# A change to a kernel

A Trainium2 kernel in Tile for eight cores. Each change is traced through the code before it is run; then its result is given, and at the end why.

## The inputs

From the reference program:

~~~python
kernel_name = 'mk_macaron_d1_jaxref_r8_359144'
~~~

The reference program's inputs, by name, type and shape, before any split over the cores:

~~~text
L0_attn_x: bfloat16 [2, 1024, 128]
L0_attn_Wq: bfloat16 [16, 128, 64]
L0_attn_Wk: bfloat16 [16, 128, 64]
L0_attn_Wv: bfloat16 [16, 128, 64]
L0_attn_Wo: bfloat16 [1024, 128]
L0_attn_gamma: bfloat16 [128]
L0_attn_beta: bfloat16 [128]
L0_ffn_shared_w1: bfloat16 [512, 128]
L0_ffn_shared_b1: bfloat16 [512]
L0_ffn_shared_w2: bfloat16 [128, 512]
L0_ffn_shared_b2: bfloat16 [128]
L0_ffn_router_w: bfloat16 [8, 128]
L0_ffn_router_b: bfloat16 [8]
L0_ffn_spec_w1: bfloat16 [8, 512, 128]
L0_ffn_spec_b1: bfloat16 [8, 512]
L0_ffn_spec_w2: bfloat16 [8, 128, 512]
L0_ffn_spec_b2: bfloat16 [8, 128]
~~~

## The kernel

This version passes the check below.

~~~python
from contextlib import ExitStack
from concourse import mybir, bass
F32 = mybir.dt.float32
BF = mybir.dt.bfloat16
U32 = mybir.dt.uint32
AF = mybir.ActivationFunctionType
OP = mybir.AluOpType
ENG = mybir.EngineType
GROUPS = [list(range(8))]
ALL = ("core_a", "core_b", "hbm")
def input_shard_spec():
    return {
        "L0_attn_x": (None, ALL, None),
        "L0_attn_Wq": (ALL, None, None),
        "L0_attn_Wk": (ALL, None, None),
        "L0_attn_Wv": (ALL, None, None),
        "L0_attn_Wo": (ALL, None),
    }
def kernel(tc, ins, outs):
    nc = tc.nc
    PS = bass.MemoryType.PSUM
    with (
        tc.tile_pool(name="const", bufs=1) as cp,
        tc.tile_pool(name="hbuf", bufs=7) as hp,
        tc.tile_pool(name="pbuf", bufs=4) as pp,
        tc.tile_pool(name="ps", bufs=2, space=PS) as ps_s,
        tc.tile_pool(name="pw", bufs=2, space=PS) as ps_w,
        tc.tile_pool(name="po", bufs=2, space=PS) as ps_o,
        tc.manual_schedule(engines={ENG.PE, ENG.Activation, ENG.DVE, ENG.Pool, ENG.SP}),
    ):
        Kernel(nc, tc, ins, outs, cp, hp, pp, ps_s, ps_w, ps_o).run()
class Kernel:
    def __init__(self, nc, tc, ins, outs, cp, hp, pp, ps_s, ps_w, ps_o):
        self.nc, self.tc, self.ins, self.out = nc, tc, ins, outs[0]
        self.cp, self.hp, self.pp, self.ps_s, self.ps_w, self.ps_o = cp, hp, pp, ps_s, ps_w, ps_o
        self.uid = 0
    def T(self, shape, dt, name):
        self.uid += 1
        return self.cp.tile(shape, dt, name=f"{name}_{self.uid}")
    def loads(self):
        nc, ins, T = self.nc, self.ins, self.T
        self.x0 = T([128, 2, 128], BF, "x0")
        nc.sync.dma_start(out=self.x0[:], in_=ins["L0_attn_x"].rearrange("b p d -> p b d"))
        w1_e, w2_e = ins["L0_ffn_spec_w1"], ins["L0_ffn_spec_w2"]
        self.w1raw, self.w2 = [None] * 9, [None] * 9
        def tr1(lo, hi):
            t = T([128, (hi - lo) * 512], BF, "w1T")
            nc.sync.dma_start_transpose(out=t[:], in_=w1_e[lo - 1 : hi - 1].rearrange("e f d -> (e f) d"))
            for e in range(lo, hi):
                self.w1raw[e] = t[:, (e - lo) * 512 : (e - lo + 1) * 512]
        def tr2(lo, hi):
            t = T([128, 4, (hi - lo) * 128], BF, "w2T")
            nc.sync.dma_start_transpose(out=t[:], in_=w2_e[lo - 1 : hi - 1].rearrange("e d f -> (e d) f"))
            for e in range(lo, hi):
                self.w2[e] = t[:, :, (e - lo) * 128 : (e - lo + 1) * 128]
        self.w1p = T([128, 9, 512], BF, "w1p")
        self.rw = T([8, 128], BF, "rw")
        self.rb = T([8, 1], BF, "rb")
        self.zero = T([128, 512], BF, "zero")
        nc.vector.memset(self.zero[:], 0.0)
        self.b2 = T([128, 128], BF, "b2")
        nc.vector.memset(self.b2[:], 0.0)
        tr1(1, 3)
        tr1(3, 5)
        nc.scalar.dma_start(out=self.rw[:], in_=ins["L0_ffn_router_w"][:, :])
        nc.scalar.dma_start(out=self.rb[:], in_=ins["L0_ffn_router_b"].rearrange("(e o) -> e o", o=1))
        tr1(5, 7)
        tr1(7, 9)
        tr2(1, 5)
        tr2(5, 7)
        tr2(7, 9)
        self.w1n, self.w2n = T([128, 4, 128], BF, "w1n"), T([128, 512], BF, "w2n")
        self.w2[0] = T([128, 4, 128], BF, "w2s")
        self.wq, self.wk, self.wv = (T([128, 2, 64], BF, n) for n in ("wq", "wk", "wv"))
        self.wo = T([128, 128], BF, "wo")
        nc.sync.dma_start(out=self.wq[:], in_=ins["L0_attn_Wq"].rearrange("h d e -> d h e"))
        nc.sync.dma_start(out=self.wk[:], in_=ins["L0_attn_Wk"].rearrange("h d e -> d h e"))
        nc.sync.dma_start(out=self.wv[:], in_=ins["L0_attn_Wv"].rearrange("h d e -> d h e"))
        nc.sync.dma_start(out=self.wo[:], in_=ins["L0_attn_Wo"][:, :])
        self.gam, self.bet = T([128, 128], BF, "gam"), T([128, 128], BF, "bet")
        nc.sync.dma_start(out=self.gam[:], in_=ins["L0_attn_gamma"].rearrange("(o d) -> o d", o=1).to_broadcast([128, 128]))
        nc.sync.dma_start(out=self.bet[:], in_=ins["L0_attn_beta"].rearrange("(o d) -> o d", o=1).to_broadcast([128, 128]))
    def consts(self):
        nc, ins, T = self.nc, self.ins, self.T
        self.ident = T([128, 128], BF, "ident")
        nc.vector.memset(self.ident[:], 0.0)
        self.amat = T([128, 128], BF, "amat")
        nc.vector.memset(self.amat[:], 0.0)
        self.mhalf = T([128, 2], F32, "mhalf")
        nc.vector.memset(self.mhalf[:], -0.5)
        self.vaug = [T([128, 8, 2, 65], BF, f"vaug{b}") for b in range(2)]
        self.xnb = [T([128, 128], BF, f"xnb{b}") for b in range(2)]
        self.combp = [T([128, 128], BF, f"combp{b}") for b in range(2)]
        for b in range(2):
            nc.vector.memset(self.xnb[b][:, 127:128], 1.0)
            nc.vector.memset(self.combp[b][:], 0.0)
            nc.vector.memset(self.combp[b][:, 8:9], 1.0)
        i = self.ident[:]
        a = self.amat[:]
        nc.gpsimd.affine_select(out=a, in_=a, pattern=[[0, 128]], compare_op=OP.not_equal, fill=-1.0, base=-127, channel_multiplier=1)
        nc.gpsimd.affine_select(out=a, in_=a, pattern=[[-1, 128]], compare_op=OP.not_equal, fill=1.0, base=0, channel_multiplier=1)
        nc.gpsimd.affine_select(out=i, in_=i, pattern=[[-1, 128]], compare_op=OP.not_equal, fill=1.0, base=0, channel_multiplier=1)
        self.tri = T([128, 128], BF, "tri")
        nc.vector.memset(self.tri[:], 0.0)
        nc.gpsimd.affine_select(out=self.tri[:], in_=self.tri[:], pattern=[[1, 128]], compare_op=OP.is_ge, fill=-1e30, base=0, channel_multiplier=-1)
        nc.gpsimd.dma_start(out=self.w1p[127:128, 0, :], in_=ins["L0_ffn_shared_b1"].rearrange("(o f) -> o f", o=1))
        nc.gpsimd.dma_start(out=self.w1p[127:128, 1:9, :], in_=ins["L0_ffn_spec_b1"].rearrange("(o e) f -> o e f", o=1))
        self.negi = T([128, 128], BF, "negi")
        nc.vector.memset(self.negi[:], 0.0)
        self.iota8 = T([128, 2, 2, 8], F32, "iota8")
        for b in range(2):
            nc.vector.memset(self.vaug[b][:, :, :, 64:65], 1.0)
        nc.vector.memset(self.osend[0][:, 128:130], 0.0)
        self.rhl = T([8, 2, 128], BF, "rhl")
        nc.vector.memset(self.rhl[:, 1, 127:128], 0.0)
        warm = T([128, 1], F32, "warm")
        nc.scalar.activation(warm[:], self.mhalf[:, 0:1], AF.Gelu_apprx_tanh)
    def late_consts(self):
        nc, ins = self.nc, self.ins
        nc.gpsimd.dma_start(out=self.w1n[:], in_=ins["L0_ffn_shared_w1"].rearrange("(p c) d -> p c d", c=4))
        nc.gpsimd.dma_start(out=self.w2n[:], in_=ins["L0_ffn_shared_w2"][:, :])
        n = self.negi[:]
        nc.gpsimd.affine_select(out=n, in_=n, pattern=[[-1, 128]], compare_op=OP.not_equal, fill=-1.0, base=0, channel_multiplier=1)
        nc.gpsimd.iota(self.iota8[:], pattern=[[0, 4], [1, 8]], base=0, channel_multiplier=0, allow_small_or_imprecise_dtypes=True)
        nc.gpsimd.dma_start(out=self.b2[0:8, :], in_=ins["L0_ffn_spec_b2"][:, :])
        nc.gpsimd.dma_start(out=self.b2[8:9, :], in_=ins["L0_ffn_shared_b2"].rearrange("(o d) -> o d", o=1))
    def prep_shared(self, on_act):
        nc = self.nc
        pw = self.ps_w.tile([128, 512], F32, name="pw", tag="w")
        for c in range(4):
            out = pw[0:127, :].rearrange("d (p c) -> d c p", c=4)[:, c, :]
            nc.tensor.matmul(out, lhsT=self.w1n[:, c, 0:127], rhs=self.ident[:], start=True, stop=False)
            nc.tensor.matmul(out, lhsT=self.w1n[:, c, 127:128].to_broadcast([128, 127]), rhs=self.negi[:], start=False, stop=True)
        (nc.scalar.copy if on_act else nc.vector.tensor_copy)(self.w1p[0:127, 0, :], pw[0:127, :])
    def prep_shared2(self, on_act):
        nc = self.nc
        pt = self.ps_w.tile([128, 4, 128], BF, name="pt4", tag="w")
        for c in range(4):
            nc.tensor.transpose(pt[:, c, :], self.w2n[:, c * 128 : (c + 1) * 128], self.ident[:])
        (nc.scalar.copy if on_act else nc.vector.tensor_copy)(self.w2[0][:], pt[:])
    def router(self):
        nc = self.nc
        nc.scalar.copy(self.rhl[:, 0, 0:127], self.rw[:, 0:127])
        nc.scalar.copy(self.rhl[:, 0, 127:128], self.rb[:])
        nc.scalar.mul(self.rhl[:, 1, 0:127], self.rw[:, 127:128].to_broadcast([8, 127]), -1.0)
    def router_T(self):
        nc, T, rhl = self.nc, self.T, self.rhl
        prt = self.ps_w.tile([128, 2, 8], BF, name="prt", tag="w")
        for k in range(2):
            nc.tensor.transpose(prt[:, k, :], rhl[:, k, :], self.ident[0:8, 0:8])
        self.rT = T([128, 2, 8], BF, "rT")
        nc.vector.tensor_copy(self.rT[:], prt[:])
    def rstd(self, srcs, eps):
        nc, T = self.nc, self.T
        n = len(srcs)
        mv = T([128, n, 2], F32, "mv")
        for i, s in enumerate(srcs):
            st = T([128, 6], F32, "st")
            nc.vector.bn_stats(st[:], s)
            nc.vector.bn_aggr(mv[:, i, :], st[:])
        return self.rs(mv, n, eps)
    def rs(self, mv, n, eps):
        nc, T = self.nc, self.T
        rs = T([128, n], F32, "rs")
        ve = T([128, n], F32, "ve")
        nc.vector.tensor_scalar_add(ve[:], mv[:, :, 1], eps)
        nc.gpsimd.tensor_tensor(rs[:], ve[:], self.mhalf[:, 0:n], op=OP.pow)
        return [(mv[:, i, 0:1], rs[:, i : i + 1]) for i in range(n)]
    def normal(self, out, src, m):
        self.nc.vector.tensor_scalar(out, src, m[0], m[1], op0=OP.subtract, op1=OP.mult)
    def transposed(self, src, out):
        pt = self.ps_w.tile([128, 128], BF, name="pt", tag="w")
        self.nc.tensor.transpose(pt[:], src, self.ident[:])
        self.nc.vector.tensor_copy(out, pt[:])
    def logits(self, xnT, n, between=None, tag="w"):
        nc, T = self.nc, self.T
        pl = (self.ps_s if tag == "s" else self.ps_w).tile([128, n, 8], F32, name="pl", tag=tag)
        m8 = T([128, n, 8], F32, "m8")
        for i in range(n):
            for k in range(2):
                nc.tensor.matmul(pl[:, i, :], lhsT=xnT[i][:], rhs=self.rT[:, k, :], start=(k == 0), stop=(k == 1))
        lg = T([128, n, 8], F32, "lg")
        nc.vector.tensor_copy(lg[:], pl[:])
        if between:
            between()
        for i in range(n):
            nc.vector.max(m8[:, i, :], lg[:, i, :])
        df = T([128, n], F32, "df")
        nc.vector.tensor_tensor(df[:], m8[:, :, 0], m8[:, :, 1], op=OP.subtract)
        return lg, m8, df
    def top2(self, lg, m8, df, n, between=None):
        nc, T = self.nc, self.T
        th, ix = T([128, n], F32, "th"), T([128, n, 8], U32, "ix")
        nc.scalar.activation(th[:], df[:], AF.Tanh, scale=0.5)
        for i in range(n):
            nc.vector.max_index(ix[:, i, :], m8[:, i, :], lg[:, i, :])
        if between:
            between()
        ixf = T([128, n, 2], F32, "ixf")
        nc.vector.tensor_copy(ixf[:], ix[:, :, 0:2])
        eq = T([128, n, 2, 8], F32, "eq")
        wide = ixf[:].rearrange("p n (k o) -> p n k o", o=1).to_broadcast([128, n, 2, 8])
        nc.vector.tensor_tensor(eq[:], self.iota8[:, 0:n], wide, op=OP.is_equal)
        return th, eq
    def gate_weights(self, th, eq, n, halves, rows=True):
        nc, T = self.nc, self.T
        gw = T([128, n, 2], F32, "gw")
        nc.vector.tensor_scalar(gw[:, :, 0], th[:], 0.25, 0.25, op0=OP.mult, op1=OP.add)
        nc.vector.tensor_scalar(gw[:, :, 1], th[:], -0.25, 0.25, op0=OP.mult, op1=OP.add)
        wide = gw[:].rearrange("p n (k o) -> p n k o", o=1).to_broadcast([128, n, 2, 8])
        nc.vector.tensor_tensor(eq[:], eq[:], wide, op=OP.mult)
        return self.gate_rows(self.gate_sum(eq, n), halves) if rows else None
    def gate_sum(self, eq, n):
        comb = self.T([128, n, 8], F32, "comb")
        self.nc.vector.tensor_tensor(comb[:], eq[:, :, 0, :], eq[:, :, 1, :], op=OP.add)
        return comb
    def gate_rows(self, comb, halves):
        nc = self.nc
        for i, b in enumerate(halves):
            nc.vector.tensor_copy(self.combp[b][:, 0:8], comb[:, i, :])
        return {b: comb[:, i, :] for i, b in enumerate(halves)}
    def gate_transposes(self, halves):
        nc = self.nc
        out = {}
        for b in halves:
            cT = self.T([128, 128], BF, "cT")
            self.transposed(self.combp[b][:], cT[:])
            out[b] = cT
        return out
    def warm(self, n, tag="s"):
        if n:
            pz = {"s": self.ps_s, "w": self.ps_w, "o": self.ps_o}[tag].tile([128, 512], F32, name="pz", tag=tag)
            for _ in range(n):
                self.nc.tensor.matmul(pz[:], lhsT=self.zero[:, 0:128], rhs=self.zero[:], start=True, stop=True)
    def prep(self, e, on_act, tag="w"):
        nc = self.nc
        pw = (self.ps_w if tag == "w" else self.ps_o).tile([128, 512], F32, name="pw", tag=tag)
        nc.tensor.matmul(pw[:], lhsT=self.amat[:], rhs=self.w1raw[e], start=True, stop=True)
        if on_act:
            nc.scalar.copy(self.w1p[0:127, e, :], pw[0:127, :])
        else:
            nc.vector.tensor_copy(self.w1p[0:127, e, :], pw[0:127, :])
    def up(self, es, xnT, n):
        ph = self.ps_s.tile([128, 4 * len(es), n], F32, name="ph", tag="s")
        for k, e in enumerate(es):
            for c in range(4):
                self.nc.tensor.matmul(ph[:, 4 * k + c, :], lhsT=self.w1p[:, e, c * 128 : (c + 1) * 128], rhs=xnT, start=True, stop=True)
        return ph
    def gelu(self, ph, es, n):
        hb = self.hp.tile([128, 4 * len(es), n], BF, name="hb", tag="h")
        self.nc.scalar.activation(hb[:], ph[:], AF.Gelu_apprx_tanh)
        return hb
    def down(self, hb, es, b, cT, tag="o"):
        nc = self.nc
        py = (self.ps_w if tag == "w" else self.ps_o).tile([128, len(es), 128], F32, name="py", tag=tag)
        for k, e in enumerate(es):
            for c in range(4):
                nc.tensor.matmul(py[:, k, :], lhsT=hb[:, 4 * k + c, :], rhs=self.w2[e][:, c, :], start=(c == 0), stop=(c == 3 and e > 0))
            if e == 0:
                nc.tensor.matmul(py[:, k, :], lhsT=cT[b][:], rhs=self.b2[:], start=False, stop=True)
        return py
    def add_up(self, py, es, b, comb, src, acc, last, join=8):
        nc = self.nc
        for k, e in enumerate(es):
            if e == 0:
                nc.vector.scalar_tensor_tensor(last, py[:, k, :], 0.5, acc[0], op0=OP.mult, op1=OP.add)
                continue
            gate, a = comb[b][:, e - 1 : e], acc[0 if e == join + 2 else 1 - e % 2]
            if e == 2:
                nc.vector.tensor_scalar(a, py[:, k, :], gate, None, op0=OP.mult)
            else:
                nc.vector.scalar_tensor_tensor(a, py[:, k, :], gate, src if e == 1 else a, op0=OP.mult, op1=OP.add)
            if e == join:
                nc.vector.tensor_tensor(acc[0], acc[0], acc[1], op=OP.add)
    def ffn1(self, open_collective):
        T, es = self.T, self.EXPERTS
        src = {b: self.x0[:, b, :] for b in range(2)}
        xnT = [T([128, 128], BF, "xnT1") for _ in range(2)]
        up = lambda b, k: self.up(es[k], xnT[b][:], 128)
        self.warm(6)
        ms = [self.rstd([src[b]], 1e-5)[0] for b in range(2)]
        self.late_consts()
        self.router()
        h, cT, py = {}, {}, {}
        def up1(b, k):
            h[b, k] = self.gelu(up(b, k), es[k], 128)
        self.normal(self.xnb[0][:, 0:127], src[0][:, 0:127], ms[0])
        self.prep(1, True)
        self.prep(2, True, "o")
        self.router_T()
        self.normal(self.xnb[1][:, 0:127], src[1][:, 0:127], ms[1])
        self.transposed(self.xnb[0][:], xnT[0][:])
        self.prep(3, False, "o")
        up1(0, 0)
        self.transposed(self.xnb[1][:], xnT[1][:])
        self.prep(4, False)
        lm = self.logits(xnT, 2, lambda: self.prep(5, True, "o"))
        self.prep(6, False)
        up1(0, 1)
        self.prep(7, True, "o")
        self.prep(8, False)
        ph02 = up(0, 2)
        te = self.top2(*lm, 2)
        h[0, 2] = self.gelu(ph02, es[2], 128)
        comb = self.gate_weights(*te, 2, [0, 1])
        self.nc.gpsimd.tensor_scalar(self.b2[0:8, :], self.b2[0:8, :], 2.0, None, op0=OP.mult)
        self.cc = open_collective()
        acc = T([128, 2, 128], F32, "x1")
        acc2 = T([128, 2, 128], F32, "x1e")
        self.x1 = {b: acc[:, b, :] for b in range(2)}
        def mm(b, k):
            py[b, k] = self.down(h[b, k], es[k], b, cT)
        def add(b, k):
            self.add_up(py[b, k], es[k], b, comb, src[b], (self.x1[b], acc2[:, b, :]), self.x1[b])
        up1(0, 3)
        self.prep_shared(False)
        mm(0, 0)
        add(0, 0)
        up1(1, 0)
        self.prep_shared2(False)
        mm(0, 1)
        add(0, 1)
        up1(0, 4)
        mm(0, 2)
        add(0, 2)
        cT.update(self.gate_transposes([0, 1]))
        mm(0, 3)
        add(0, 3)
        up1(1, 1)
        mm(0, 4)
        add(0, 4)
        up1(1, 2)
        m = self.rstd([self.x1[0]], 1e-5)[0]
        mm(1, 0)
        add(1, 0)
        up1(1, 3)
        self.ln2(0, m)
        mm(1, 1)
        self.ln2_send(0)
        up1(1, 4)
        self.load_table(AF.Exp)
        add(1, 1)
        for k in (2, 3, 4):
            mm(1, k)
            add(1, k)
        self.warm(1)
    def load_table(self, func):
        self.nc.scalar.activation(self.T([128, 1], F32, "tab")[:], self.mhalf[:, 0:1], func)
    def ln2(self, b, m):
        self.xn2[b] = self.T([128, 128], BF, "xn2")
        self.normal(self.xn2[b][:], self.x1[b], m)
    def ln2_send(self, b):
        s = self.T([128, 128], BF, "xsend")
        self.transposed(self.xn2[b][:], s[:])
        n = self.cc.remote_dma_broadcast_einops(self.xa[b][:], s[:], remote_sem=self.cc.sems[b], repeat="R p f -> S p R f")
        self.cc.wait_inc(self.cc.sems[b], n, acquire=[self.xa[b][:]])
    def qkv(self, b, half, what, on_act=False, tag="w"):
        nc = self.nc
        xT = self.xa[b][:].rearrange("p r t -> p (r t)")
        sl = slice(half * 512, (half + 1) * 512)
        copy = nc.scalar.copy if on_act else nc.vector.tensor_copy
        pool = self.ps_w if tag == "w" else self.ps_o
        if what != "v":
            w, out = (self.wq, self.qT[b]) if what == "q" else (self.wk, self.kT[b])
            pq = pool.tile([128, 4, 128], F32, name="pq", tag=tag)
            nc.tensor.matmul(pq[:], lhsT=w[:].rearrange("p h e -> p (h e)"), rhs=xT[:, sl], start=True, stop=True)
            for lo, hi in ((0, 2), (2, 4)) if (b, half, what) == (0, 0, "k") else ((0, 4),):
                copy(out[:, half * 4 + lo : half * 4 + hi, :], pq[:, lo:hi, :])
        else:
            pv = pool.tile([128, 4, 128], F32, name="pv", tag=tag)
            for i in range(4):
                t0 = half * 4 + i
                nc.tensor.matmul(pv[:, i, :], lhsT=xT[:, t0 * 128 : (t0 + 1) * 128], rhs=self.wv[:].rearrange("p h e -> p (h e)"), start=True, stop=True)
            copy(self.vaug[b][:, half * 4 : half * 4 + 4, :, 0:64], pv[:].rearrange("p i (h e) -> p i h e", h=2))
    def scores(self, b, u, on_pe):
        nc = self.nc
        s = self.ps_s.tile([128, 2, 4, 128], F32, name="s", tag="s")
        for k, (j, i) in enumerate(u):
            last = not (on_pe and i == j)
            for h in range(2):
                hs = slice(h * 64, (h + 1) * 64)
                nc.tensor.matmul(s[:, h, k, :], lhsT=self.kT[b][hs, i, :], rhs=self.qT[b][hs, j, :], start=True, stop=last)
            if not last:
                for h in range(2):
                    nc.tensor.matmul(s[:, h, k, :], lhsT=self.ident[:], rhs=self.tri[:], start=False, stop=True)
        return s
    def probs(self, u, s, on_pe):
        nc = self.nc
        p = self.pp.tile([128, 2, 4, 128], BF, name="p", tag="P")
        nc.scalar.activation(p[:], s[:], AF.Exp, scale=0.125)
        for k, (j, i) in enumerate(u):
            if i == j and not on_pe:
                d = p[:, :, k, :]
                nc.gpsimd.affine_select(out=d, in_=d, pattern=[[0, 2], [1, 128]], compare_op=OP.is_ge, fill=0.0, base=0, channel_multiplier=-1)
        return p
    def av(self, b, u, p):
        nc, done = self.nc, []
        for k, (j, i) in enumerate(u):
            g = self.group(b, j)
            if (b, g) not in self.o:
                self.o[b, g] = self.ps_o.tile([128, len(g), 2, 65], F32, name="o", tag="o")
            for h in range(2):
                first, last = (g[0], 0, 0) == (j, i, h), (g[-1], g[-1], 1) == (j, i, h)
                nc.tensor.matmul(self.o[b, g][:, j - g[0], h, :], lhsT=p[:, h, k, :], rhs=self.vaug[b][:, i, h, :], start=first, stop=last)
            if last:
                done.append(g)
        return done
    def group(self, b, j):
        return (j,) if b == 1 and j >= 6 else (j - j % 2, j - j % 2 + 1)
    def norm(self, b, g):
        nc, o, n = self.nc, self.o.pop((b, g)), len(g)
        rz = self.rz[:, b, g[0] : g[0] + n]
        nc.vector.reciprocal(rz, o[:, :, :, 64])
        ob = self.T([128, n, 2, 64], BF, "ob")
        nc.vector.tensor_tensor(ob[:], o[:, :, :, 0:64], rz.rearrange("p a (h o) -> p a h o", o=1).to_broadcast([128, n, 2, 64]), op=OP.mult)
        return ob
    def turn(self, g, ob, on_act=False):
        nc, n = self.nc, len(g)
        pt = self.ps_w.tile([128, n, 128], BF, name="pto", tag="w")
        for k in range(n):
            nc.tensor.transpose(pt[:, k, :], ob[:, k].rearrange("p h e -> p (h e)"), self.ident[:])
        oT = self.T([128, n, 128], BF, "oT")
        (nc.scalar.copy if on_act else nc.vector.tensor_copy)(oT[:], pt[:])
        return oT
    def project(self, b, g, oT, on_act=False):
        nc, n = self.nc, len(g)
        py = self.ps_w.tile([128, n, 128], F32, name="pyo", tag="w")
        for k in range(n):
            nc.tensor.matmul(py[:, k, :], lhsT=oT[:, k, :], rhs=self.wo[:], start=True, stop=True)
        (nc.scalar.copy if on_act else nc.vector.tensor_copy)(self.ysend[b][:, g[0] : g[0] + n, :], py[:])
    def send_y(self, b):
        n = self.cc.remote_dma_broadcast_einops(self.yr[b][:], self.ysend[b][:], remote_sem=self.cc.sems[2 + b], rearrange="R P S F -> S P R F")
        self.cc.wait_inc(self.cc.sems[2 + b], n, acquire=[self.yr[b][:]])
    UNITS = [[(j, i) for j in range(8) for i in range(j + 1)][k : k + 4] for k in range(0, 36, 4)]
    def attention(self, fillers, pe_masks):
        units = [(b, u) for b in range(2) for u in self.UNITS]
        n = len(units)
        self.o = {}
        S = {0: self.scores(*units[0], False)}
        P = {}
        later = []
        behind = 0
        for i in range(n - 1):
            P[i] = self.probs(units[i][1], S[i], i >= pe_masks)
            S[i + 1] = self.scores(*units[i + 1], i + 1 >= pe_masks)
            for due in [x for x in later if x[0] <= i]:
                due[1]()
                later.remove(due)
            for f in fillers.get(i, []):
                f()
            while behind < n - 3 and behind + (1 if behind >= pe_masks - 1 else 2) <= i:
                b, u = units[behind]
                for g in self.av(b, u, P[behind]):
                    self.after_group(b, g, i, later)
                behind += 1
        p = self.probs(units[n - 1][1], S[n - 1], True)
        assert behind == n - 3 and len(later) == 1 and units[n - 1][0] == 1
        P[n - 1] = p
        return later[0][1], [lambda k=k: self.av(1, units[k][1], P[k]) for k in range(n - 3, n)]
    def after_group(self, b, g, i, later):
        cell = {}
        ob = self.norm(b, g)
        def one():
            cell["oT"] = self.turn(g, ob)
        def two():
            self.project(b, g, cell["oT"], b == 1 and g[0] == 4)
        soon = g[0] == 6 or b == 1 and g[0] >= 4
        later += [(i + 1 if soon else i + 2, one), (i + 2 if soon else i + 3, two)]
    def ysum(self, b, tag="w"):
        nc = self.nc
        py = (self.ps_s if tag == "s" else self.ps_w).tile([128, 128], F32, name="pys", tag=tag)
        nc.tensor.matmul(py[:], lhsT=self.ident[:], rhs=self.xn2[b][:], start=True, stop=False)
        for r in range(8):
            nc.tensor.matmul(py[:], lhsT=self.ident[:], rhs=self.yr[b][:, r, :], start=False, stop=(r == 7))
        return py
    def ln3_start(self, y):
        self.mv3 = self.T([128, 1, 2], F32, "mv")
        st = self.T([128, 6], F32, "st")
        self.nc.vector.bn_stats(st[:], y[:])
        self.nc.vector.bn_aggr(self.mv3[:, 0, :], st[:])
    def ln3(self, b, y):
        nc, T = self.nc, self.T
        (self.m3,) = self.rs(self.mv3, 1, 1e-3)
        self.yn = T([128, 128], F32, "yn")
        nc.vector.scalar_tensor_tensor(self.yn[:], y[:], self.m3[0], self.gam[:], op0=OP.subtract, op1=OP.mult)
    def ln3_end(self, b):
        nc, T = self.nc, self.T
        self.x2[b] = T([128, 128], F32, "x2")
        nc.vector.scalar_tensor_tensor(self.x2[b][:], self.yn[:], self.m3[1], self.x1b[b][:], op0=OP.mult, op1=OP.add)
    def ln4_start(self, b, between=None):
        self.mv4 = self.T([128, 1, 2], F32, "mv")
        st = self.T([128, 6], F32, "st")
        self.nc.vector.bn_stats(st[:], self.x2[b][:])
        if between:
            between()
        self.nc.vector.bn_aggr(self.mv4[:, 0, :], st[:])
    def ln4(self, b):
        (self.m4,) = self.rs(self.mv4, 1, 1e-5)
    def ln4_end(self, b):
        self.normal(self.xnb[b][:, 0:127], self.x2[b][:, 0:127], self.m4)
    def ln4_T(self, b):
        self.xnT2[b] = self.T([128, 128], BF, "xnT2")
        self.transposed(self.xnb[b][:], self.xnT2[b][:])
    def in_range(self):
        nc, T = self.nc, self.T
        rz = self.rz[:].rearrange("p b j h -> p (b j h)")
        c, e = T([128, 32], F32, "c"), T([128, 32], F32, "e")
        nc.vector.tensor_scalar(c[:], rz, 1e-20, 1e20, op0=OP.max, op1=OP.min)
        nc.vector.tensor_tensor(e[:], c[:], rz, op=OP.is_equal)
        nc.vector.tensor_reduce(self.osend[0][:, 128:129], e[:], axis=mybir.AxisListType.X, op=OP.min)
    def all_in_range(self):
        nc, T = self.nc, self.T
        f = T([128, 1], BF, "f")
        nc.vector.tensor_reduce(f[:], self.orec[0][:, :, 128], axis=mybir.AxisListType.X, op=OP.min)
        pf = self.ps_w.tile([1, 1], F32, name="pf", tag="w")
        nc.tensor.matmul(pf[:], lhsT=f[:], rhs=self.combp[0][:, 8:9], start=True, stop=True)
        cnt = T([1, 1], mybir.dt.int32, "cnt")
        nc.vector.tensor_copy(cnt[:], pf[:])
        return cnt
    def guarded_attention(self, b, amask):
        nc, T = self.nc, self.T
        for j in range(8):
            g = (j,)
            o = self.o[b, g] = self.ps_o.tile([128, 1, 2, 65], F32, name="o", tag="o")
            for h in range(2):
                hs = slice(h * 64, (h + 1) * 64)
                s = self.ps_s.tile([128, 8, 128], F32, name="s", tag="s")
                for i in range(0, j + 1, 4):
                    k = min(i + 4, j + 1)
                    nc.tensor.matmul(s[:, i:k, :], lhsT=self.qT[b][hs, j, :], rhs=self.kT[b][hs, i:k, :], start=True, stop=True)
                nc.vector.tensor_tensor(s[:, j, :], s[:, j, :], amask[:], op=OP.add)
                m = self.hp.tile([128, 2], F32, name="m", tag="m")
                nc.vector.tensor_reduce(m[:, 0:1], s[:, 0 : j + 1, :], axis=mybir.AxisListType.XY, op=OP.max)
                nc.vector.tensor_scalar(m[:, 1:2], m[:, 0:1], -0.125, None, op0=OP.mult)
                p = self.pp.tile([128, 8, 128], BF, name="pg", tag="P")
                nc.scalar.activation(p[:, 0 : j + 1, :], s[:, 0 : j + 1, :], AF.Exp, scale=0.125, bias=m[:, 1:2])
                pt = self.ps_w.tile([128, 8, 128], BF, name="ptg", tag="w")
                for i in range(j + 1):
                    nc.tensor.transpose(pt[:, i, :], p[:, i, :], self.ident[:])
                pT = self.pp.tile([128, 8, 128], BF, name="pTg", tag="P")
                nc.vector.tensor_copy(pT[:, 0 : j + 1, :], pt[:, 0 : j + 1, :])
                for i in range(j + 1):
                    nc.tensor.matmul(o[:, 0, h, :], lhsT=pT[:, i, :], rhs=self.vaug[b][:, i, h, :], start=(h == 0 and i == 0), stop=(h == 1 and i == j))
            self.project(b, g, self.turn(g, self.norm(b, g)))
    def again(self, shared):
        nc, tc = self.nc, self.tc
        amask = self.T([128, 128], F32, "amask")
        nc.gpsimd.memset(amask[:], 0.0)
        nc.gpsimd.affine_select(out=amask[:], in_=amask[:], pattern=[[-1, 128]], compare_op=OP.is_ge, fill=-3e38, base=0, channel_multiplier=1)
        for b in range(2):
            self.guarded_attention(b, amask)
        with tc.collective(replica_groups=GROUPS, shared_outs=shared, sems=6) as self.cc:
            for b in range(2):
                self.send_y(b)
            for b in range(2):
                y = self.ysum(b)
                self.ln3_start(y)
                self.ln3(b, y)
                self.ln3_end(b)
                self.ln4_start(b)
                self.ln4(b)
                self.ln4_end(b)
                self.ln4_T(b)
                self.gates(b)
                self.ffn2(b, {k: self.up(self.EXPERTS[k], self.xnT2[b][:], 128) for k in range(2)}, {}, {})
                self.finish(b)
    def finish(self, b):
        nc, osend = self.nc, self.osend[b]
        pattern = "R p f -> S p R f" if b == 0 else "R (q t) f -> S q R t f"
        n = self.cc.remote_dma_broadcast_einops(self.orec[b][:], osend[:], remote_sem=self.cc.sems[4 + b], repeat=pattern, sizes=None if b == 0 else {"t": 2})
        self.cc.wait_inc(self.cc.sems[4 + b], n, acquire=[self.orec[b][:]])
        if b == 0:
            nc.sync.dma_start(out=self.out[0].rearrange("(r p) d -> p r d", p=128), in_=self.orec[0][:, :, 0:128])
        else:
            nc.sync.dma_start(out=self.out[1].rearrange("(r q t) d -> q r (t d)", q=64, t=2), in_=self.orec[1][:].rearrange("q r t d -> q r (t d)"))
    def gates_start(self, b):
        self.de = self.top2(*self.logits([self.xnT2[b]], 1), 1)
    def gates_end(self, b):
        self.comb[b] = self.gate_weights(*self.de, 1, [b])[b]
    def gates(self, b):
        self.gates_start(b)
        self.gates_end(b)
    def ffn2(self, b, ph, mid, post):
        acc, es = [self.T([128, 128], F32, "x3")[:] for _ in range(2)], self.EXPERTS
        cT, hb = {}, {}
        for k in range(5):
            if k not in hb:
                hb[k] = self.gelu(ph[k], es[k], 128)
            if k + 2 < 5:
                ph[k + 2] = self.up(es[k + 2], self.xnT2[b][:], 128)
            if k == 2 and mid:
                for i in (3, 4):
                    hb[i] = self.gelu(ph[i], es[i], 128)
            if k == 1:
                cT = self.gate_transposes([b])
            py = self.down(hb[k], es[k], b, cT)
            for f in mid.get(k, []):
                f()
            self.add_up(py, es[k], b, self.comb, self.x2[b][:], acc, self.osend[b][:, 0:128])
            for f in post.get(k, []):
                f()
    def tail(self, up):
        E, x2 = self.EXPERTS, self.x2
        ph, hb, py, cT, ix = {}, {}, {}, {}, {}
        acc = [[self.T([128, 128], F32, "x3")[:] for _ in range(2)] for _ in range(2)]
        def U(b, k):
            ph[b, k] = up(b, k)
        def G(b, k):
            hb[b, k] = self.gelu(ph[b, k], E[k], 128)
        def D(b, k):
            py[b, k] = self.down(hb[b, k], E[k], b, cT, "w" if (5 * b + k) % 3 == 2 else "o")
        def A(b, k, *which):
            for w in which or range(len(E[k])):
                self.add_up(py[b, k][:, w : w + 1, :], E[k][w : w + 1], b, self.comb, x2[b][:], acc[b], self.osend[b][:, 0:128], 6)
        def cT_(b):
            cT.update(self.gate_transposes([b]))
        lm = self.logits([self.xnT2[0]], 1)
        U(0, 0)
        y = self.ysum(1)
        U(0, 1)
        G(0, 0)
        de = self.top2(*lm, 1)
        self.ln3_start(y)
        self.ln3(1, y)
        self.gate_weights(*de, 1, [0], False)
        G(0, 1)
        self.ln3_end(1)
        rows = self.gate_sum(de[1], 1)
        self.ln4_start(1, lambda: self.comb.update(self.gate_rows(rows, [0])))
        self.ln4(1)
        U(0, 2)
        D(0, 0)
        G(0, 2)
        U(0, 3)
        cT_(0)
        A(0, 0)
        D(0, 1)
        G(0, 3)
        self.ln4_end(1)
        U(0, 4)
        D(0, 2)
        G(0, 4)
        A(0, 1)
        self.ln4_T(1)
        D(0, 3)
        lm = self.logits([self.xnT2[1]], 1, lambda: A(0, 2, 0), "s")
        U(1, 0)
        G(1, 0)
        D(0, 4)
        U(1, 1)
        de = self.top2(*lm, 1, lambda: A(0, 2, 1))
        self.gate_weights(*de, 1, [1], False)
        G(1, 1)
        A(0, 3, 0)
        self.comb.update(self.gate_rows(self.gate_sum(de[1], 1), [1]))
        A(0, 3, 1)
        A(0, 4)
        self.finish(0)
        U(1, 2)
        G(1, 2)
        D(1, 0)
        U(1, 3)
        A(1, 0)
        G(1, 3)
        D(1, 1)
        U(1, 4)
        cT_(1)
        G(1, 4)
        A(1, 1)
        for k in (2, 3, 4):
            D(1, k)
            A(1, k)
    EXPERTS = ([1, 2], [3, 4], [5, 6], [7, 8], [0])
    def run(self):
        T, tc = self.T, self.tc
        two = lambda shape, dt, name: [T(shape, dt, name + str(b)) for b in range(2)]
        self.xn2, self.x1b, self.x2, self.xnT2, self.comb = ({} for _ in range(5))
        self.xa, self.yr, self.orec, self.ysend = (two([128, 8, 128], BF, n) for n in ("xa", "yr", "orec", "ysend"))
        self.orec[1] = T([64, 8, 2, 128], BF, "orec1")
        self.orec[0] = T([128, 8, 130], BF, "orec0")
        self.qT, self.kT = two([128, 8, 128], BF, "qT"), two([128, 8, 128], BF, "kT")
        self.rz = T([128, 2, 8, 2], F32, "rz")
        self.osend = [T([128, 130], BF, "osend0"), T([128, 128], BF, "osend1")]
        self.loads()
        self.consts()
        shared = [t[:] for t in self.xa + self.yr + self.orec]
        with ExitStack() as stack:
            self.ffn1(lambda: stack.enter_context(tc.collective(replica_groups=GROUPS, shared_outs=shared, sems=6)))
            self.qkv(0, 0, "k")
            self.qkv(0, 0, "q", True)
            self.qkv(0, 0, "v", False, "o")
            self.qkv(0, 1, "q", True, "o")
            m1 = self.rstd([self.x1[1]], 1e-5)[0]
            Q = lambda b, half, w: (lambda: self.qkv(b, half, w))
            st = {}
            def l2():
                self.ln2(1, m1)
            def l2s():
                self.ln2_send(1)
                for b in range(2):
                    self.x1b[b] = T([128, 128], F32, "x1b")
                    self.nc.gpsimd.tensor_tensor(self.x1b[b][:], self.x1[b], self.bet[:], op=OP.add)
            up = lambda b, k: self.up(self.EXPERTS[k], self.xnT2[b][:], 128)
            rest = self.attention(
                {
                    0: [Q(0, 1, "k"), l2, lambda: self.warm(1, "o")],
                    1: [l2s, Q(0, 1, "v"), lambda: self.warm(1, "o")],
                    5: [Q(1, 0, "q")],
                    6: [Q(1, 0, "k")],
                    7: [Q(1, 0, "v")],
                    8: [Q(1, 1, "q")],
                    9: [Q(1, 1, "k")],
                    10: [Q(1, 1, "v")],
                    12: [lambda: self.send_y(0)],
                    16: [lambda: st.update(y=self.ysum(0, "s"))],
                },
                15,
            )
            wo45, avs = rest
            avs[0]()
            ob6 = self.norm(1, (6,))
            avs[1]()
            avs[2]()
            self.ln3_start(st["y"])
            ob7 = self.norm(1, (7,))
            oT6 = self.turn((6,), ob6, True)
            wo45()
            self.warm(1)
            self.ln3(0, st["y"])
            oT7 = self.turn((7,), ob7)
            self.project(1, (6,), oT6, True)
            self.load_table(AF.Gelu_apprx_tanh)
            self.ln3_end(0)
            self.warm(1)
            self.project(1, (7,), oT7)
            self.send_y(1)
            self.ln4_start(0)
            self.ln4(0)
            self.warm(4)
            self.in_range()
            self.ln4_end(0)
            self.ln4_T(0)
            self.tail(up)
            st["n"] = self.all_in_range()
            self.finish(1)
        n = self.nc.values_load(st["n"][0:1, 0:1], min_val=0, max_val=128)
        with tc.If(n < 128):
            self.again(shared)
~~~

## The check

Each version is built for the chip and then run in the instruction-level simulator with its race detector on. The run must end, and the outputs must be finite and agree with the reference within bounds. A version can fail by a data race, a semaphore race, a deadlock, NaN or inf, wrong values, a read of memory that it has not written, or a refusal by the build. The simulator fills memory that was never written with NaN and refuses most reads of bytes that still belong to an earlier tile. Tile gives a tile its slot at its first write; tiles of one tag take their slots in the order in which the code first writes them, while other ready work may be reordered; a deadlock over slots is found when the kernel is built.

## Change 1, to the kernel above

~~~diff
--- before.py
+++ after.py
@@ -107,7 +107,7 @@
         nc.gpsimd.dma_start(out=self.w1p[127:128, 1:9, :], in_=ins["L0_ffn_spec_b1"].rearrange("(o e) f -> o e f", o=1))
         self.negi = T([128, 128], BF, "negi")
         nc.vector.memset(self.negi[:], 0.0)
-        self.iota8 = T([128, 2, 2, 8], F32, "iota8")
+        self.iota8 = T([128, 2, 2, 8], U32, "iota8")
         for b in range(2):
             nc.vector.memset(self.vaug[b][:, :, :, 64:65], 1.0)
         nc.vector.memset(self.osend[0][:, 128:130], 0.0)
@@ -121,7 +121,7 @@
         nc.gpsimd.dma_start(out=self.w2n[:], in_=ins["L0_ffn_shared_w2"][:, :])
         n = self.negi[:]
         nc.gpsimd.affine_select(out=n, in_=n, pattern=[[-1, 128]], compare_op=OP.not_equal, fill=-1.0, base=0, channel_multiplier=1)
-        nc.gpsimd.iota(self.iota8[:], pattern=[[0, 4], [1, 8]], base=0, channel_multiplier=0, allow_small_or_imprecise_dtypes=True)
+        nc.gpsimd.iota(self.iota8[:], pattern=[[0, 4], [1, 8]], base=0, channel_multiplier=0)
         nc.gpsimd.dma_start(out=self.b2[0:8, :], in_=ins["L0_ffn_spec_b2"][:, :])
         nc.gpsimd.dma_start(out=self.b2[8:9, :], in_=ins["L0_ffn_shared_b2"].rearrange("(o d) -> o d", o=1))
     def prep_shared(self, on_act):
@@ -196,10 +196,8 @@
             nc.vector.max_index(ix[:, i, :], m8[:, i, :], lg[:, i, :])
         if between:
             between()
-        ixf = T([128, n, 2], F32, "ixf")
-        nc.vector.tensor_copy(ixf[:], ix[:, :, 0:2])
         eq = T([128, n, 2, 8], F32, "eq")
-        wide = ixf[:].rearrange("p n (k o) -> p n k o", o=1).to_broadcast([128, n, 2, 8])
+        wide = ix[:, :, 0:2].rearrange("p n (k o) -> p n k o", o=1).to_broadcast([128, n, 2, 8])
         nc.vector.tensor_tensor(eq[:], self.iota8[:, 0:n], wide, op=OP.is_equal)
         return th, eq
     def gate_weights(self, th, eq, n, halves, rows=True):
@@ -217,7 +215,7 @@
     def gate_rows(self, comb, halves):
         nc = self.nc
         for i, b in enumerate(halves):
-            nc.vector.tensor_copy(self.combp[b][:, 0:8], comb[:, i, :])
+            nc.gpsimd.tensor_copy(self.combp[b][:, 0:8], comb[:, i, :])
         return {b: comb[:, i, :] for i, b in enumerate(halves)}
     def gate_transposes(self, halves):
         nc = self.nc
@@ -259,21 +257,19 @@
             if e == 0:
                 nc.tensor.matmul(py[:, k, :], lhsT=cT[b][:], rhs=self.b2[:], start=False, stop=True)
         return py
-    def add_up(self, py, es, b, comb, src, acc, last, join=8):
+    def add_up(self, py, es, b, comb, src, acc, last, join, final):
         nc = self.nc
         for k, e in enumerate(es):
-            if e == 0:
-                nc.vector.scalar_tensor_tensor(last, py[:, k, :], 0.5, acc[0], op0=OP.mult, op1=OP.add)
-                continue
-            gate, a = comb[b][:, e - 1 : e], acc[0 if e == join + 2 else 1 - e % 2]
+            py_e, a = py[:, k, :], acc[e in (2, 4, 6, join)]
             if e == 2:
-                nc.vector.tensor_scalar(a, py[:, k, :], gate, None, op0=OP.mult)
+                nc.vector.tensor_scalar(a, py_e, comb[b][:, 1:2], None, op0=OP.mult)
             else:
-                nc.vector.scalar_tensor_tensor(a, py[:, k, :], gate, src if e == 1 else a, op0=OP.mult, op1=OP.add)
+                gate = comb[b][:, e - 1 : e] if e else 0.5
+                nc.vector.scalar_tensor_tensor(last if e == final else a, py_e, gate, src if e == 1 else a, op0=OP.mult, op1=OP.add)
             if e == join:
                 nc.vector.tensor_tensor(acc[0], acc[0], acc[1], op=OP.add)
     def ffn1(self, open_collective):
-        T, es = self.T, self.EXPERTS
+        T, es = self.T, ([1, 2], [3, 4], [5, 6], [7, 8], [0])
         src = {b: self.x0[:, b, :] for b in range(2)}
         xnT = [T([128, 128], BF, "xnT1") for _ in range(2)]
         up = lambda b, k: self.up(es[k], xnT[b][:], 128)
@@ -311,7 +307,7 @@
         def mm(b, k):
             py[b, k] = self.down(h[b, k], es[k], b, cT)
         def add(b, k):
-            self.add_up(py[b, k], es[k], b, comb, src[b], (self.x1[b], acc2[:, b, :]), self.x1[b])
+            self.add_up(py[b, k], es[k], b, comb, src[b], (self.x1[b], acc2[:, b, :]), self.x1[b], 8, 0)
         up1(0, 3)
         self.prep_shared(False)
         mm(0, 0)
@@ -596,7 +592,7 @@
             py = self.down(hb[k], es[k], b, cT)
             for f in mid.get(k, []):
                 f()
-            self.add_up(py, es[k], b, self.comb, self.x2[b][:], acc, self.osend[b][:, 0:128])
+            self.add_up(py, es[k], b, self.comb, self.x2[b][:], acc, self.osend[b][:, 0:128], 6, 8)
             for f in post.get(k, []):
                 f()
     def tail(self, up):
@@ -611,7 +607,7 @@
             py[b, k] = self.down(hb[b, k], E[k], b, cT, "w" if (5 * b + k) % 3 == 2 else "o")
         def A(b, k, *which):
             for w in which or range(len(E[k])):
-                self.add_up(py[b, k][:, w : w + 1, :], E[k][w : w + 1], b, self.comb, x2[b][:], acc[b], self.osend[b][:, 0:128], 6)
+                self.add_up(py[b, k][:, w : w + 1, :], E[k][w : w + 1], b, self.comb, x2[b][:], acc[b], self.osend[b][:, 0:128], 6, 8)
         def cT_(b):
             cT.update(self.gate_transposes([b]))
         lm = self.logits([self.xnT2[0]], 1)
@@ -664,13 +660,13 @@
         G(1, 3)
         D(1, 1)
         U(1, 4)
+        A(1, 1)
         cT_(1)
         G(1, 4)
-        A(1, 1)
         for k in (2, 3, 4):
             D(1, k)
             A(1, k)
-    EXPERTS = ([1, 2], [3, 4], [5, 6], [7, 8], [0])
+    EXPERTS = ([1, 2], [3, 4], [5, 6], [0, 7], [8])
     def run(self):
         T, tc = self.T, self.tc
         two = lambda shape, dt, name: [T(shape, dt, name + str(b)) for b in range(2)]
~~~

### Trace

1. Hunks in order.
 - `consts`: `iota8` goes from F32 to U32, shape [128,2,2,8] kept.
 - `late_consts`: the `iota` loses `allow_small_or_imprecise_dtypes=True`.
 - `top2`: `ixf` and its DVE copy go; `wide` is now a view of `ix[:, :, 0:2]` (U32).
 - `gate_rows`: the copy into `combp[b][:, 0:8]` moves from DVE to Pool.
 - `add_up`: the accumulator index becomes `acc[e in (2, 4, 6, join)]`, expert 0 takes the common branch, and `final` names who writes `last`.
 - `ffn1`: keeps the old expert list locally and passes `8, 0`.
 - `ffn2` and `tail`'s `A`: pass `6, 8`.
 - `tail`: `A(1, 1)` moves before `cT_(1)` and `G(1, 4)`.
 - `EXPERTS`: the last two entries become `[0, 7], [8]`. Tags s, w, o and h are touched by this order.

2. `iota8` as U32. `[[0, 4], [1, 8]]` yields 32 values, each 0..7, and the tile holds 2·2·8 = 32 elements of 4 bytes, so size and bytes are unchanged. Values 0..7 are exact integers in an integer tile, so the dropped allowance for imprecise dtypes has nothing to allow. `top2` is the only printed reader, and both inputs of its compare are now U32, so no mixed reading remains.

3. Does the compare still give 0.0/1.0? `nc.vector.tensor_tensor(eq[:], self.iota8[:, 0:n], wide, op=OP.is_equal)` has an F32 output. The Trainium skill's VectorE page says compute is fp32 internally, integer operands are converted, and they are exact below 2^24. Indices 0..7 compare exactly. `eq` is then multiplied by `gw` as F32, as before.

4. Is the shape of `wide` legal? For n = 2 its free dims are [8,2],[1,2],[0,8]; the n and k steps no longer merge, since the row pitch is 8 and not 2. That is three free dims. The skill's scalar-operand page describes the `tensor_tensor` layout as three 3-D patterns, and the SBUF page carries partitions separately as an active-channel count, so three free dims fit. For n = 1 only [1,2],[0,8] remain. The bytes read are `ix[:, i, 0:2]`, written by `nc.vector.max_index(ix[:, i, :], ...)` for every i in the loop just above. Nothing unwritten is read, and the dependence on `ix` is on a tile access that Tile tracks.

5. Pool copy in `gate_rows`. Source `comb` is F32 in SBUF from `gate_sum`; destination `combp` is BF in SBUF. No PSUM operand, so Pool may do it, and a casting copy is not a DMA cast. Columns 0:8 are written, leaving column 8 (the 1.0) alone. Who reads it? `self.transposed(self.combp[b][:], cT[:])` on PE, a cross-engine dependence through a tile, which gets its wait. Earlier writer: the DVE memset, likewise tracked.

6. Could the new Pool position form a cycle? In `ffn1` the two copies sit before the `b2` doubling and `open_collective()`; they need only DVE's `gate_sum`, which needs `top2`, already issued. In the tail, `gate_rows(rows, [0])` runs inside `ln4_start(1, ...)`, ahead of the `pow` of `ln4(1)`; its input `rows` is made before that call. For b = 1 the copy precedes `finish(0)`, so no receive of that finish stands in front of it. Earlier Pool work includes `ln4(0)`'s `pow`, and nothing it needs waits on these copies. No edge runs backwards.

7. `add_up` in `ffn1`, join 8, final 0. e = 1: `acc[0]` = py·gate + src. e = 2: membership true, `acc[1]` = py·gate. 3, 5, 7 go to `acc[0]`; 4, 6, 8 to `acc[1]`. At 8 the sum goes to `acc[0]`. e = 0: index False, `gate` = 0.5 because `e` is falsy, target `last`, which is `x1[b]`, the same view as `acc[0]`. The result equals the former special branch.

8. `add_up` in tail and `ffn2`, join 6, final 8. 1, 3, 5 accumulate in `acc[0]`; 2, 4, 6 in `acc[1]`; join at 6. Then e = 0: `0 in (2,4,6,6)` is False, so `acc[0]` += 0.5·py in place. e = 7: `acc[0]`. Does e = 8 land in the stale `acc[1]`? 8 is not in (2,4,6,6), so input is `acc[0]`, and the output is `osend`. All nine terms are counted once. `last` is written once, by expert 8, before `finish`.

9. Split calls. `A(0, 2, 0)` does 5, `A(0, 2, 1)` does 6 and the join, `A(0, 3, 0)` does expert 0 and `A(0, 3, 1)` does 7, then `A(0, 4)`. The join precedes expert 0 in DVE program order. `which=(0,)` is a non-empty tuple, so `w` is 0 as meant.

10. `down` with `[0, 7]`. k = 0: four matmuls with stop False, then `lhsT=cT[b][:]` with stop True. k = 1: expert 7 starts with `start=(c == 0)`. Both sit in one bank (2·128·4 = 1024 bytes), and the second start clears the bank's written-bits. Per the PSUM page only the bits go, not the data, and expert 0's group has already ended, so no add is lost.

11. Is `cT[b]` present one step earlier? In the tail `cT_(0)` precedes `D(0, 1)`, thus `D(0, 3)`; `cT_(1)` precedes the loop holding `D(1, 3)`. In `ffn2`, `cT` is assigned at k = 1, used at k = 3. `ffn1` still uses expert 0 at k = 4, after its `cT.update`. `b2` rows keep their factor 2 against the 0.5.

12. Slots. `ph` is [128,8,128] F32 (4 KiB, two banks) for k = 3 and one bank for k = 4. Tags stay at 2·2 + 2 + 2 = 8 banks. Allocation counts and order are unchanged: the lists still have five entries, and `hb` still takes one of 7 slots each. `w1p[:, 0]` and `w2[0]` were filled in `prep_shared` and `prep_shared2`.

13. Moved `A(1, 1)`. It reads `py[1,1]` from `D(1, 1)`, issued three lines before, and `comb[1]`, set before `A(0, 3, 1)`. It frees its o slot earlier on DVE. `cT_(1)`'s w tile follows `D(1, 0)`, whose reader `A(1, 0)` was issued. No wait points forward.

14. `again` uses `self.EXPERTS[k]` only for k in 0, 1, unchanged entries, then `ffn2` with the order of step 8.

15. Weighing: no fault found. The riskiest new access is the three-dim U32 broadcast of `ix`; it is closed by the full `max_index` write and the 3-D operand layout. The reordered expert sum is closed by `acc[e in (2, 4, 6, join)]` sending 0, 7 and 8 to `acc[0]` after the join. The version is expected to pass, with a small remainder for a dtype check in the builder.

Verdict before the run: it passes the check (chance of passing: 90 in 100).

### Result

The version passed the check.

## Why change 1 passed

A near version read memory that it had not written, or went out of bounds:

~~~text
concourse.bass_interp.WorkerFailure: Worker process crashed during simulation: 1 (exit code 1), 2 (exit code 1), 3 (exit code 1), 4 (exit code 1), 5 (exit code 1), 6 (exit code 1), 7 (exit code 1), 8 (exit code 1)
Worker 1 raised RuntimeError: Attempt to read data for sbuf tensor w1p_19_133 (id: 22) accessed memory that's partially uninitialized
(The other workers' errors are in this exception's `raised`, and on stderr.)
~~~

From that version to this one:

~~~diff
--- before.py
+++ after.py
@@ -258,17 +258,17 @@
                 nc.tensor.matmul(py[:, k, :], lhsT=cT[b][:], rhs=self.b2[:], start=False, stop=True)
         return py
-    def add_up(self, py, es, b, comb, src, acc, last):
+    def add_up(self, py, es, b, comb, src, acc, last, join, final):
         nc = self.nc
         for k, e in enumerate(es):
-            py_e, a = py[:, k, :], acc[e in (2, 4, 6)]
+            py_e, a = py[:, k, :], acc[e in (2, 4, 6, join)]
             if e == 2:
                 nc.vector.tensor_scalar(a, py_e, comb[b][:, 1:2], None, op0=OP.mult)
             else:
                 gate = comb[b][:, e - 1 : e] if e else 0.5
-                nc.vector.scalar_tensor_tensor(last if e == 8 else a, py_e, gate, src if e == 1 else a, op0=OP.mult, op1=OP.add)
-            if e == 6:
+                nc.vector.scalar_tensor_tensor(last if e == final else a, py_e, gate, src if e == 1 else a, op0=OP.mult, op1=OP.add)
+            if e == join:
                 nc.vector.tensor_tensor(acc[0], acc[0], acc[1], op=OP.add)
     def ffn1(self, open_collective):
-        T, es = self.T, self.EXPERTS
+        T, es = self.T, ([1, 2], [3, 4], [5, 6], [7, 8], [0])
         src = {b: self.x0[:, b, :] for b in range(2)}
         xnT = [T([128, 128], BF, "xnT1") for _ in range(2)]
@@ -308,5 +308,5 @@
             py[b, k] = self.down(h[b, k], es[k], b, cT)
         def add(b, k):
-            self.add_up(py[b, k], es[k], b, comb, src[b], (self.x1[b], acc2[:, b, :]), self.x1[b])
+            self.add_up(py[b, k], es[k], b, comb, src[b], (self.x1[b], acc2[:, b, :]), self.x1[b], 8, 0)
         up1(0, 3)
         self.prep_shared(False)
@@ -593,5 +593,5 @@
             for f in mid.get(k, []):
                 f()
-            self.add_up(py, es[k], b, self.comb, self.x2[b][:], acc, self.osend[b][:, 0:128])
+            self.add_up(py, es[k], b, self.comb, self.x2[b][:], acc, self.osend[b][:, 0:128], 6, 8)
             for f in post.get(k, []):
                 f()
@@ -608,5 +608,5 @@
         def A(b, k, *which):
             for w in which or range(len(E[k])):
-                self.add_up(py[b, k][:, w : w + 1, :], E[k][w : w + 1], b, self.comb, x2[b][:], acc[b], self.osend[b][:, 0:128])
+                self.add_up(py[b, k][:, w : w + 1, :], E[k][w : w + 1], b, self.comb, x2[b][:], acc[b], self.osend[b][:, 0:128], 6, 8)
         def cT_(b):
             cT.update(self.gate_transposes([b]))
~~~

The easiest place to break is the new `EXPERTS = ([1, 2], [3, 4], [5, 6], [0, 7], [8])`. In `ffn1`, `up1(0, 3)` is written before `self.prep_shared(False)`, which alone fills `self.w1p[0:127, 0, :]`. Until then only partition 127 of that block comes from another writer, the `L0_ffn_shared_b1` DMA. With the new list, k = 3 would be experts 0 and 7, and `up` would read `self.w1p[:, 0, ...]` with 127 of 128 partitions unwritten.

The near version did that through `T, es = self.T, self.EXPERTS`. Its message names `w1p_19_133` as "partially uninitialized"; it does not name the reading instruction, but `up1(0, 3)` is the only read of `w1p` in that version that is written before its fill. The rule is the checker's: an ordinary matmul, like those in `up`, may not read memory never written.

Here `es = ([1, 2], [3, 4], [5, 6], [7, 8], [0])` keeps expert 0 at k = 4, and `up1(0, 4)` follows both `prep_shared` calls. The tail and `ffn2` use the new order only after `ffn1`, when `w1p[:, 0]` is full.

For the two orders `add_up` takes two endings through `join, final`: 8, 0 in `ffn1` and 6, 8 later. Each makes one join and one write through the `last` argument, which in `ffn1` is the same view as `acc[0]`.

The trace in hindsight. The outcome was reached, but the deciding risk was closed only in part. Step 11 notes that "`ffn1` still uses expert 0 at k = 4", checking it against `cT`. Step 12 says `w1p[:, 0]` was "filled in `prep_shared`" without placing `up1(0, 3)` before that call or `up1(0, 4)` after it.

Step 13 is false in "issued three lines before": the order is `D(1, 1)`, `U(1, 4)`, `A(1, 1)`, so two lines. Its conclusion stands.

The result settles, for the builder and simulator, the U32 compare with the three-dim broadcast and the Pool copy into `combp`, which steps 3 to 6 accepted by argument. Nothing about a chip follows; that is not run.

To carry over. When a shared processing order is changed, check every loop that uses it against the points where each item's weights are first prepared. A loop that interleaves preparation with use may need to keep the old order.
